# A change to a kernel

A Trainium2 kernel in Tile for eight cores. Each change is traced through the code before it is run; then its result is given, and at the end why.

## The reference

~~~python
import numpy as np
import jax
import jax.numpy as jnp
def _softmax(x, axis=-1):
    return jax.nn.softmax(x, axis=axis)
def _gelu(x):
    return jax.nn.gelu(x, approximate=True)
def _silu(x):
    return jax.nn.silu(x)
def _sigmoid(x):
    return jax.nn.sigmoid(x)
def _layernorm(x, axis=-1, eps=1e-05):
    m = jnp.mean(x, axis=axis, keepdims=True)
    v = jnp.var(x, axis=axis, keepdims=True)
    return (x - m) / jnp.sqrt(v + eps)
def _scatter_add(tgt, idx, src, axis=0):
    return tgt.at[idx].add(src)
def _segment_sum(src, seg, n):
    return jax.ops.segment_sum(src, seg, n)
kernel_name = 'mk_prb_d1_jaxref_r4_9d6eb3'
def setup_float32(seed: int=0):
    np.random.seed(seed)
    _w = jnp.asarray
    def _L0_attn_setup():
        import jax, jax.numpy as jnp
        import numpy as np
        N_HEAD = 16
        MA_K = 0.02
        LEAKY_SLOPE = 0.02
        NEG_INF = -1000000000.0
        def _heads(t, H):
            B, T, C = t.shape
            return t.reshape(B, T, H, C // H).transpose(0, 2, 1, 3)
        key = jax.random.key(0)
        k1, k2, k3, k4 = jax.random.split(key, 4)
        B, T, C = (2, 512, 256)
        x = jax.random.normal(k1, (B, T, C), dtype=jnp.float32)
        s = 1.0 / np.sqrt(C)
        W_attn = jax.random.normal(k2, (C, 2 * C), dtype=jnp.float32) * s
        W_k2 = jax.random.normal(k3, (C, C), dtype=jnp.float32) * s
        W_proj = jax.random.normal(k4, (C, C), dtype=jnp.float32) * s
        return {'x': x, 'W_attn': W_attn, 'W_k2': W_k2, 'W_proj': W_proj}
    _L0_attn_in = _L0_attn_setup()
    def _L0_ffn_setup():
        import jax, jax.numpy as jnp
        import numpy as np
        DIM = 256
        def _reference_tuple_inner(x, W_r, W_k, W_v, mu_r, mu_k):
            B, T, C = x.shape
            x_prev = jnp.concatenate([jnp.zeros((B, 1, C), x.dtype), x[:, :-1, :]], axis=1)
            xr = mu_r * x + (1.0 - mu_r) * x_prev
            xk = mu_k * x + (1.0 - mu_k) * x_prev
            r = jax.nn.sigmoid(jnp.einsum('btc,dc->btd', xr, W_r))
            k = jnp.einsum('btc,dc->btd', xk, W_k)
            k_act = jnp.square(jax.nn.relu(k))
            out = r * jnp.einsum('btc,dc->btd', k_act, W_v)
            new_state = x[:, -1, :]
            return (out, new_state)
        key = jax.random.key(0)
        ks = jax.random.split(key, 6)
        B, T, C = (8, 512, DIM)
        x = jax.random.normal(ks[0], (B, T, C), dtype=jnp.float32)
        s = 1.0 / np.sqrt(C)
        W_r = jax.random.uniform(ks[1], (C, C), jnp.float32, -s, s)
        W_k = jax.random.uniform(ks[2], (C, C), jnp.float32, -s, s)
        W_v = jax.random.uniform(ks[3], (C, C), jnp.float32, -s, s)
        mu_r = jax.random.uniform(ks[4], (C,), jnp.float32)
        mu_k = jax.random.uniform(ks[5], (C,), jnp.float32)
        return {'x': x, 'W_r': W_r, 'W_k': W_k, 'W_v': W_v, 'mu_r': mu_r, 'mu_k': mu_k}
    _L0_ffn_in = _L0_ffn_setup()
    _d = {'L0_attn_x': _L0_attn_in['x'], 'L0_attn_W_attn': _L0_attn_in['W_attn'], 'L0_attn_W_k2': _L0_attn_in['W_k2'], 'L0_attn_W_proj': _L0_attn_in['W_proj'], 'L0_ffn_W_r': _L0_ffn_in['W_r'], 'L0_ffn_W_k': _L0_ffn_in['W_k'], 'L0_ffn_W_v': _L0_ffn_in['W_v'], 'L0_ffn_mu_r': _L0_ffn_in['mu_r'], 'L0_ffn_mu_k': _L0_ffn_in['mu_k']}
    _x0 = _d['L0_attn_x']
    _d['L0_attn_x'] = jax.random.normal(jax.random.fold_in(jax.random.key(0), 1), (4, 2048, 256), dtype=_x0.dtype)
    del _x0
    return _d
def reference_float32(L0_attn_x, L0_attn_W_attn, L0_attn_W_k2, L0_attn_W_proj, L0_ffn_W_r, L0_ffn_W_k, L0_ffn_W_v, L0_ffn_mu_r, L0_ffn_mu_k):
    def _L0_attn_ref(x, W_attn, W_k2, W_proj):
        import jax, jax.numpy as jnp
        import numpy as np
        N_HEAD = 16
        MA_K = 0.02
        LEAKY_SLOPE = 0.02
        NEG_INF = -1000000000.0
        def _heads(t, H):
            B, T, C = t.shape
            return t.reshape(B, T, H, C // H).transpose(0, 2, 1, 3)
        B, T, C = x.shape
        H = N_HEAD
        d = C // H
        scale = 1.0 / jnp.sqrt(jnp.asarray(d, x.dtype))
        qk = x @ W_attn
        q, k = jnp.split(qk, 2, axis=-1)
        q = _heads(q, H)
        k = _heads(k, H)
        v = _heads(x, H)
        scores = jnp.einsum('bhtd,bhsd->bhts', q, k) * scale
        causal = jnp.tril(jnp.ones((T, T), dtype=bool))
        scores = jnp.where(causal, scores, NEG_INF)
        attn = jax.nn.softmax(scores, axis=-1)
        y = jnp.einsum('bhts,bhsd->bhtd', attn, v)
        e = v[:, :, 1:, :] - y[:, :, :-1, :]
        k2 = _heads(x[:, :-1, :] @ W_k2, H)
        q2 = q[:, :, 1:, :]
        qa = -jax.nn.leaky_relu(-q2 * scale, negative_slope=LEAKY_SLOPE)
        ka = jax.nn.sigmoid(MA_K * (k2 * scale))
        w = jnp.einsum('bhtd,bhsd->bhts', qa, ka)
        w = jnp.tril(w)
        y2 = jnp.einsum('bhts,bhsd->bhtd', w, e)
        y2 = jnp.concatenate([jnp.zeros_like(y2[:, :, :1, :]), y2], axis=2)
        def merge(t):
            return t.transpose(0, 2, 1, 3).reshape(B, T, C)
        return merge(y) @ W_proj + merge(y2) @ W_proj
    def _L0_ffn_ref(x, W_r, W_k, W_v, mu_r, mu_k):
        import jax, jax.numpy as jnp
        import numpy as np
        DIM = 256
        def _reference_tuple_inner(x, W_r, W_k, W_v, mu_r, mu_k):
            B, T, C = x.shape
            x_prev = jnp.concatenate([jnp.zeros((B, 1, C), x.dtype), x[:, :-1, :]], axis=1)
            xr = mu_r * x + (1.0 - mu_r) * x_prev
            xk = mu_k * x + (1.0 - mu_k) * x_prev
            r = jax.nn.sigmoid(jnp.einsum('btc,dc->btd', xr, W_r))
            k = jnp.einsum('btc,dc->btd', xk, W_k)
            k_act = jnp.square(jax.nn.relu(k))
            out = r * jnp.einsum('btc,dc->btd', k_act, W_v)
            new_state = x[:, -1, :]
            return (out, new_state)
        return _reference_tuple_inner(x, W_r, W_k, W_v, mu_r, mu_k)[0]
    x = L0_attn_x
    xn = _layernorm(x, axis=-1)
    x = x + _L0_attn_ref(xn, L0_attn_W_attn, L0_attn_W_k2, L0_attn_W_proj) + _L0_ffn_ref(xn, L0_ffn_W_r, L0_ffn_W_k, L0_ffn_W_v, L0_ffn_mu_r, L0_ffn_mu_k)
    return x
_drawn_inputs = setup_float32
def setup_float32(seed=0):
    import zlib
    import numpy as np
    out = dict(_drawn_inputs(seed))
    spreads = {}
    factors = {'L0_attn_W_k2': 64.0,
     'L0_ffn_W_r': 8.0,
     'L0_ffn_W_k': 8.0,
     'L0_ffn_W_v': 8.0,
     'L0_ffn_mu_r': 8.0,
     'L0_ffn_mu_k': 8.0,
     'L0_attn_W_attn': 8.0,
     'L0_attn_W_proj': 6.532}
    for name, (base, spread) in spreads.items():
        noise = np.random.default_rng([zlib.crc32(name.encode()), seed]).standard_normal(out[name].shape)
        drawn = base * np.exp(spread * noise) if base else spread * noise
        out[name] = jnp.asarray(drawn.astype(out[name].dtype))
    for name, factor in factors.items():
        out[name] = (out[name] * factor).astype(out[name].dtype)
    return out
def setup_inputs():
    return {k: jnp.asarray(v).astype(jnp.bfloat16) for k, v in setup_float32(0).items()}
def reference(**inputs):
    out = reference_float32(**{k: v.astype(jnp.float32) for k, v in inputs.items()})
    return jax.tree.map(lambda v: v.astype(jnp.bfloat16), out)
~~~

## The kernel

This version passes the check below. Parts that the changes do not touch are left out, as marked.

~~~python
import collections
import contextlib
import ml_dtypes
import numpy as np
from concourse import mybir
import concourse.bass as bass
from concourse.kernels.custom_comms.mesh import tile_mesh_allgather_device, tile_mesh_alltoall_device
AF = mybir.ActivationFunctionType
ALU = mybir.AluOpType
AX = mybir.AxisListType
BF = mybir.dt.bfloat16
F32 = mybir.dt.float32
RG = [list(range(8))]
NEG = -1.0e30
class Ring:
    def __init__(self, n=3):
        self.n, self.i, self.free, self.pend = n, 0, [0.0] * n, []
    def take(self):
        s = self.i % self.n
        self.i += 1
        self.pend.append(s)
        return s
    def at(self, d=0):
        return self.free[(self.i + d) % self.n]
    def done(self, t):
        for s in self.pend:
            self.free[s] = t
        self.pend = []
class Lane:
    def __init__(self):
        self.q = collections.deque()
        self.ready = 0.0
def input_shard_spec():
    return {}
def kernel(tc, ins, outs):
    nc = tc.nc
# ... lines 37 to 43 left out
    hf = pid % 2
    edge = np.ones((8, 16), np.float32)
    edge[0, 0:4] = 0.0
    edge_t = nc.inline_tensor(edge)
    bf = ml_dtypes.bfloat16
    r = np.arange(128)
    ident_t = nc.inline_tensor(np.eye(128, dtype=np.float32).astype(bf))
    pos = 32 * np.arange(4)[None, :, None] + (r % 32)[:, None, None]
    mlo_n = np.where(r[None, None, :] > pos, NEG, 0.0)
    mhi_n = np.where(r[None, None, :] < pos, NEG, 0.0)
    i32_n = ((r % 32)[:, None] == np.arange(32)[None, :]).astype(np.float32)
    mask_t = nc.inline_tensor(np.concatenate([mlo_n.reshape(128, 512), mhi_n.reshape(128, 512), i32_n], axis=1).astype(np.float32).astype(bf))
    kb_n = (r % 32 == 16).astype(np.float32)[:, None]
    sm_n = np.broadcast_to((r // 32)[:, None, None, None] == np.arange(4)[None, None, :, None], (128, 2, 4, 16)).reshape(128, 128)
    cf_t = nc.inline_tensor(np.concatenate([kb_n, sm_n.astype(np.float32)], axis=1).astype(np.float32))
    es = contextlib.ExitStack()
    with es:
        cst = es.enter_context(tc.sbuf_pool(name="cst", bufs=1))
        wk = es.enter_context(tc.sbuf_pool(name="wk", bufs=2))
        ptp = es.enter_context(tc.sbuf_pool(name="ptp", bufs=5))
        ps_m = es.enter_context(tc.psum_pool(name="ps_m", bufs=2))
        ps_e = es.enter_context(tc.psum_pool(name="ps_e", bufs=3))
        ps_v = es.enter_context(tc.psum_pool(name="ps_v", bufs=1))
        ring = Ring()
        def misc(shape, dt=F32):
            ring.take()
            return ps_e.tile(shape, dt, name="pe")
        xa = [cst.tile([128, 4, 256], BF, name=f"xa{k}") for k in range(4)]
        xv = [cst.tile([128, 4, 128], BF, name=f"xv{k}") for k in range(4)]
        wq_s = cst.tile([128, 2, 128], BF, name="wq_s")
        wk_s = cst.tile([128, 2, 128], BF, name="wk_s")
        wk2_s = cst.tile([128, 2, 128], BF, name="wk2_s")
        wp = cst.tile([128, 2, 256], BF, name="wp")
        def ld_x(k, eng):
            src = x[bass.ds(b, 1), 512 * k:512 * (k + 1), :].rearrange("o (i p) c -> p (o i) c", p=128)
            eng.dma_start(out=xa[k][:], in_=src)
        ident = cst.tile([128, 128], BF, name="ident")
        msk = cst.tile([128, 1056], BF, name="msk")
        cf = cst.tile([128, 129], F32, name="cf")
        ld_x(0, nc.sync)
        nc.sync.dma_start(out=ident[:], in_=ident_t[:, :])
        nc.sync.dma_start(out=cf[:], in_=cf_t[:, :])
        nc.scalar.dma_start(out=wk_s[:], in_=Wa[:, bass.ds(hf * 128 + 256, 128)].rearrange("(c p) n -> p c n", p=128))
        nc.scalar.dma_start(out=wq_s[:], in_=Wa[:, bass.ds(hf * 128, 128)].rearrange("(c p) n -> p c n", p=128))
        nc.scalar.dma_start(out=msk[:], in_=mask_t[:, :])
        nc.scalar.dma_start(out=wk2_s[:], in_=Wk2[:, bass.ds(hf * 128, 128)].rearrange("(c p) n -> p c n", p=128))
        for k in range(4):
# ... lines 91 to 96 left out
        for nm, W in (("r", Wr), ("k", Wk), ("v", Wv)):
            t = cst.tile([128, 2, 256], BF, name=f"wf_s{nm}")
            nc.sync.dma_start(out=t[:], in_=W[:, :].rearrange("(c p) n -> p c n", p=128))
            wf_s[nm] = t
        mu_s = cst.tile([128, 2, 2], BF, name="mu_s")
# ... lines 102 to 104 left out
        xo = cst.tile([128, 4, 2, 256], BF, name="xo")
# ... lines 106 to 108 left out
        xp = cst.tile([16, 256], BF, name="xp")
        nc.sync.dma_start(out=xp[0:4, :], in_=x[:, bass.ds((pid * 64 + 2047) % 2048, 1), :].rearrange("b o d -> (b o) d"))
        for k in range(1, 4):
            nc.sync.dma_start(out=xp[4 * k:4 * k + 4, :], in_=x[:, bass.ds(pid * 64 + (512 * k - 1), 1), :].rearrange("b o d -> (b o) d"))
        edge_s = cst.tile([16, 1], F32, name="edge_s")
        with nc.allow_non_contiguous_dma(reason="small"):
            nc.sync.dma_start(out=edge_s[:], in_=edge_t[bass.ds(pid, 1), :].rearrange("o p -> p o"))
        i32 = msk[:, 1024:1056]
        def mlo(g, q):
            return msk[32 * g:32 * g + 32, 128 * q:128 * q + 128]
        def mhi(g, q):
            return msk[32 * g:32 * g + 32, 512 + 128 * q:640 + 128 * q]
        kbias = cf[:, 0:1]
        smask = cf[:, 1:129]
        pads = {}
        for name in ("wkp", "wqp", "wk2p"):
            pads[name] = cst.tile([128, 2, 8, 32], BF, name=name)
            nc.vector.memset(pads[name][:], 0.0)
        wqp, wkp, wk2p = pads["wqp"], pads["wkp"], pads["wk2p"]
        def padw(dst, src):
            nc.vector.tensor_copy(dst[:, :, :, 0:16], src[:].rearrange("p c (h d) -> p c h d", d=16))
        mpad = cst.tile([128, 2, 8, 128], BF, name="mpad")
        nc.vector.memset(mpad[:], 0.0)
        phalf = cst.tile([128, 16], F32, name="phalf")
        nc.vector.memset(phalf[:], -0.5)
        vaug = [cst.tile([128, 4 * 8 * 17 + 32 - 17], BF, name=f"vaug{k}") for k in range(4)]
        for k in range(4):
            nc.gpsimd.memset(vaug[k][:, 16:544:17], 1.0)
            nc.gpsimd.memset(vaug[k][:, 544:], 0.0)
        vsh = cst.tile([128, 16, 128], BF, name="vsh")
        nc.gpsimd.memset(vsh[:, 15, :], 0.0)
        sbd = cst.tile([128, 4, 128], BF, name="sbd")
        qbd = [[cst.tile([128, 4, 512], BF, name=f"qbd{G}_{z}") for z in range(2)] for G in range(2)]
        for G in range(2):
            nc.gpsimd.memset(qbd[G][0][:], 0.0)
        ebt = [cst.tile([128, 128], BF, name=f"eb{i}") for i in range(2)]
        def late_memsets():
            for G in range(2):
                nc.gpsimd.memset(qbd[G][1][:], 0.0)
        def stats(src, n, parts, name):
            st = wk.tile([parts, n, 6], F32, name=name + "st")
            mv = cst.tile([parts, n, 2], F32, name=name + "mv")
            for i in range(n):
                nc.vector.bn_stats(st[:, i, :], src[:, i, :])
            for i in range(n):
                nc.vector.bn_aggr(mv[:, i, :], st[:, i, :])
            rs = cst.tile([parts, n], F32, name=name + "rs")
            nc.vector.tensor_scalar(rs[:], mv[:, :, 1], 1e-5, None, op0=ALU.add)
            nc.gpsimd.tensor_tensor(rs[:], rs[:], phalf[0:parts, 0:n], op=ALU.pow)
            return mv, rs
        xnT = [cst.tile([128, 2, 512], BF, name=f"xnT{k}") for k in range(4)]
        qT = [[cst.tile([128, 512], BF, name=f"qT{G}_{k}") for k in range(4)] for G in range(2)]
        qa = [[cst.tile([128, 512], BF, name=f"qa{G}_{k}") for k in range(4)] for G in range(2)]
        kT = [[cst.tile([128, 512], BF, name=f"kT{G}_{k}") for k in range(4)] for G in range(2)]
        kaT = [[cst.tile([128, 512], BF, name=f"kaT{G}_{k}") for k in range(4)] for G in range(2)]
        kat = [cst.tile([128, 4, 256], BF, name=f"kat{k}") for k in range(4)]
        vc = cst.tile([128, 16, 128], BF, name="vc")
        def prologue(k):
            mv, rs = stats(xa[k], 4, 128, f"ln{k}")
            if k == 0:
                padw(wkp, wk_s)
                padw(wqp, wq_s)
            xn = wk.tile([128, 4, 256], BF, name="xn")
            for i in range(4):
                nc.vector.tensor_scalar(xn[:, i, :], xa[k][:, i, :], mv[:, i, 0:1], rs[:, i:i + 1], op0=ALU.subtract, op1=ALU.mult)
                nc.gpsimd.tensor_scalar(vc[:, 4 * k + i, :], xv[k][:, i, :], mv[:, i, 0:1], rs[:, i:i + 1], op0=ALU.subtract, op1=ALU.mult)
            nc.gpsimd.tensor_copy(vaug[k][:, 0:544].rearrange("p (i h d) -> p i h d", i=4, h=8)[:, :, :, 0:16], vc[:, 4 * k:4 * k + 4, :].rearrange("p i (h d) -> p i h d", d=16))
            yield
            for c in range(2):
                tp = misc([128, 512], BF)
                for i in range(4):
                    nc.tensor.transpose(tp[:, 128 * i:128 * i + 128], xn[:, i, 128 * c:128 * c + 128], ident[:])
                if k == 0 and c == 0:
                    nc.vector.tensor_copy(xnT[k][:, c, :], tp[:])
                else:
                    nc.scalar.copy(xnT[k][:, c, :], tp[:])
                yield
            def proj(w, G):
                pq = misc([128, 512], F32)
                for c in range(2):
                    nc.tensor.matmul(pq[:], w[:, c, 4 * G:4 * G + 4, :].rearrange("p h d -> p (h d)"), xnT[k][:, c, :], start=(c == 0), stop=(c == 1))
                return pq
            for G in range(2):
                pk = proj(wkp, G)
                nc.scalar.activation(kT[G][k][:], pk[:], AF.Identity, bias=kbias)
                yield
                pq = proj(wqp, G)
                if k == 0:
                    nc.vector.tensor_copy(qT[G][k][:], pq[:])
                else:
                    nc.scalar.copy(qT[G][k][:], pq[:])
                nc.scalar.activation(qa[G][k][:], pq[:], AF.Relu, scale=-0.245)
                ql = wk.tile([128, 512], BF, name="ql")
                nc.gpsimd.tensor_scalar(ql[:], qT[G][k][:], -0.005, 0.0, op0=ALU.mult, op1=ALU.add)
                nc.gpsimd.tensor_tensor(qa[G][k][:], qa[G][k][:], ql[:], op=ALU.add)
                yield
        def prologue2(k):
            for G in range(2):
                pk = misc([128, 512], F32)
                for c in range(2):
                    nc.tensor.matmul(pk[:], wk2p[:, c, 4 * G:4 * G + 4, :].rearrange("p h d -> p (h d)"), xnT[k][:, c, :], start=(c == 0), stop=(c == 1))
                nc.scalar.activation(kaT[G][k][:], pk[:], AF.Tanh, scale=0.0025)
                nc.gpsimd.tensor_scalar(kaT[G][k][:], kaT[G][k][:], 0.5, 0.5, op0=ALU.mult, op1=ALU.add)
                yield
            for i2 in range(2):
                pk = misc([128, 2, 256], F32)
                for ii in range(2):
                    i = 2 * i2 + ii
                    for c in range(2):
                        nc.tensor.matmul(pk[:, ii, :], xnT[k][:, c, 128 * i:128 * i + 128], wk2p[:, c, :, :].rearrange("p h d -> p (h d)"), start=(c == 0), stop=(c == 1))
                nc.scalar.activation(kat[k][:, 2 * i2:2 * i2 + 2, :], pk[:], AF.Tanh, scale=0.0025)
                nc.gpsimd.tensor_scalar(kat[k][:, 2 * i2:2 * i2 + 2, :], kat[k][:, 2 * i2:2 * i2 + 2, :], 0.5, 0.5, op0=ALU.mult, op1=ALU.add)
                yield
        ysb = [cst.tile([128, 4, 128], BF, name=f"ysb{k}") for k in range(4)]
        def max_items(a, n, G):
            items = []
            for i in range(a, a + n):
                k, ii = i // 4, i % 4
                L = 128 * (i + 1)
                nch = (L + 511) // 512
                mpt = wk.tile([128, 4, 4], F32, name="mpt", bufs=4)
                for c in range(nch):
                    w = min(512, L - 512 * c)
                    for gp in range(2):
                        def pe(i=i, k=k, ii=ii, c=c, w=w, gp=gp, last=(c == nch - 1)):
                            pm = ps_m.tile([128, 2, 512], F32, name="pm")
                            for g2 in range(2):
                                g = 2 * gp + g2
                                nc.tensor.matmul(pm[:, g2, 0:w], qT[G][k][32 * g:32 * g + 32, 128 * ii:128 * ii + 128], kT[G][c][32 * g:32 * g + 32, 0:w], start=True, stop=True)
                            if last:
                                for q in range(4):
                                    for g2 in range(2):
                                        g = 2 * gp + g2
                                        nc.tensor.matmul(pm[:, g2, w - 128 + 32 * q:w - 96 + 32 * q], mhi(g, q), i32[32 * g:32 * g + 32, :], start=False, stop=True, skip_group_check=True)
                            return pm
                        def dve(pm, i=i, c=c, w=w, gp=gp, mpt=mpt, nch=nch):
                            nc.vector.tensor_reduce(mpt[:, 2 * gp:2 * gp + 2, c], pm[:, :, 0:w], axis=AX.X, op=ALU.max)
                            if c == nch - 1 and gp == 1:
                                dst = mpad[:, G, i % 8, :].rearrange("p (g z) -> p g z", z=32)[:, :, 16]
                                nc.vector.tensor_reduce(dst, mpt[:, :, 0:nch], axis=AX.X, op=ALU.max, negate=True)
                        items.append((gp, pe, dve, 85 + 2.08 * w, w))
            return items
        def qaug(a, n, G):
            k, o = a // 4, 128 * (a % 4)
            pq = misc([128, 128 * n], F32)
            for c in range(2):
                nc.tensor.matmul(pq[:], wqp[:, c, 4 * G:4 * G + 4, :].rearrange("p h d -> p (h d)"), xnT[k][:, c, o:o + 128 * n], start=(c == 0), stop=(c == 1))
            for ii in range(n):
                nc.tensor.matmul(pq[:, 128 * ii:128 * ii + 128], mpad[:, G, (a + ii) % 8, :], ident[:], start=False, stop=True, skip_group_check=True)
            qg = wk.tile([128, 512], BF, name="qg", bufs=3)
            nc.scalar.copy(qg[:, 0:128 * n], pq[:])
            return qg
        class ExpUnit:
            def __init__(self, a, n, G):
                self.a, self.n, self.G = a, n, G
                self.pv = None
                self.qg = None
                self.first = True
                segs = [(j, 0, n) for j in range(a)] + [(a + d, d, n - d) for d in range(n)]
                if n == 4:
                    segs[-2], segs[-1] = segs[-1], segs[-2]
                self.items = []
                cur, w = [], 0
                for (j, d, m) in segs:
                    if w + m > 4:
                        self.items.append(cur)
                        cur, w = [], 0
                    cur.append((j, d, m, w))
                    w += m
                self.items.append(cur)
                self.todo = [(st, gp) for st in range(len(self.items)) for gp in range(2)]
                self.left = len(self.todo)
                self.pts = {}
            def width(self, st):
                return 128 * sum(m for _, _, m, _ in self.items[st])
            def pick(self, gp):
                st = self.todo[0][0]
                for it in self.todo[0:2]:
                    if it[0] == st and it[1] != gp:
                        self.todo.remove(it)
                        return it
                return self.todo.pop(0)
            def kw(self, j, g):
                return kT[self.G][j // 4][32 * g:32 * g + 32, 128 * (j % 4):128 * (j % 4) + 128]
            def pe(self, st, gp):
                gs = (2 * gp, 2 * gp + 1)
                out = []
                for g in gs:
                    ring.take()
                    out.append(ps_e.tile([128, 512], F32, name="pe"))
                for p, g in zip(out, gs):
                    q = self.qg[32 * g:32 * g + 32, :]
                    for n, (j, d, m, w) in enumerate(self.items[st]):
                        nc.tensor.matmul(p[:, 128 * w:128 * (w + m)], self.kw(j, g), q[:, 128 * d:128 * (d + m)], start=(n == 0), stop=True, skip_group_check=n > 0)
                for (j, d, m, w) in self.items[st]:
                    if j >= self.a:
                        for q in range(4):
                            for p, g in zip(out, gs):
                                o = 128 * w + 32 * q
                                nc.tensor.matmul(p[:, o:o + 32], mlo(g, q), i32[32 * g:32 * g + 32, :], start=False, stop=True, skip_group_check=True)
                return out
            def act(self, st, gp, ps):
                if st not in self.pts:
                    self.pts[st] = ptp.tile([128, 4, 512], BF, name="pt")
                w = self.width(st)
                for g2 in range(2):
                    nc.scalar.activation(self.pts[st][:, 2 * gp + g2, 0:w], ps[g2][:, 0:w], AF.Exp, scale=0.25)
            def pvmm(self, st, gp):
                a, n, G, pt = self.a, self.n, self.G, self.pts[st]
                if self.pv is None:
                    self.pv = ps_v.tile([128, n, 4, 32], F32, name="pv")
                for g in (2 * gp, 2 * gp + 1):
                    for (j, d, m, w) in self.items[st]:
                        for ii in range(d, d + m):
                            o = 128 * (w + ii - d)
                            c = 17 * (8 * (j % 4) + 4 * G + g)
                            nc.tensor.matmul(self.pv[:, ii, g, :], pt[:, g, o:o + 128], vaug[j // 4][:, c:c + 32], start=self.first, stop=True, skip_group_check=True)
                            self.first = False
                self.left -= 1
                if self.left == 0:
                    k, o = a // 4, a % 4
                    rl = wk.tile([128, 4, 4, 1], F32, name="rl")
                    nc.vector.reciprocal(rl[:, 0:n], self.pv[:, :, :, 16:17])
                    nc.vector.tensor_tensor(ysb[k][:, o:o + n, 64 * G:64 * G + 64].rearrange("p i (g d) -> p i g d", d=16), self.pv[:, :, :, 0:16], rl[:, 0:n].to_broadcast([128, n, 4, 16]), op=ALU.mult)
                    return True
                return False
        sacc = [cst.tile([128, 128], F32, name=f"sacc{i}") for i in range(2)]
        zT = [cst.tile([128, 512], BF, name=f"zT{k}") for k in range(4)]
        ztok = [cst.tile([128, 4, 128], BF, name=f"ztok{z}") for z in range(2)]
        linw = {}
        def lin(i):
            k, ii = i // 4, i % 4
            while "v" not in done or ("p2", k) not in done:
                yield 0, 0, 0, 1000
            if ii == 0:
                for G in range(2):
                    for g in range(4):
                        nc.gpsimd.tensor_copy(qbd[G][k % 2][32 * g:32 * g + 32, g, :], qa[G][k][32 * g:32 * g + 32, :])
                yield 0, 0, 0, 5000 if k == 0 else 0
            eb = ebt[i % 2]
            nc.gpsimd.tensor_tensor(eb[:], ysb[k][:, ii, :], vsh[:, i, :], op=ALU.subtract)
            wts = []
            for G in range(2):
                pw = misc([128, 4, 128], F32)
                nc.tensor.matmul(pw[:], kaT[G][k][:, 128 * ii:128 * ii + 128], qbd[G][k % 2][:, :, 128 * ii:128 * ii + 128], start=True, stop=True)
                wt = wk.tile([128, 4, 128], BF, name="wt", bufs=4)
                nc.scalar.copy(wt[:], pw[:])
                nc.gpsimd.affine_select(out=wt[:], in_=wt[:], compare_op=ALU.is_ge, fill=0.0, base=-1, pattern=[[0, 4], [1, 128]], channel_multiplier=-1)
                wts.append(wt)
                yield 260, 478, 0, 0
            if i < 15:
                pst = misc([128, 2, 64], F32)
                for G in range(2):
                    nc.tensor.matmul(pst[:, G, :], kat[k][:, ii, 128 * G:128 * G + 128], eb[:, 64 * G:64 * G + 64], start=(G == 0), stop=True, skip_group_check=True)
                sa = sacc[i % 2]
                if i == 0:
                    nc.scalar.copy(sa[:], pst[:].rearrange("p g d -> p (g d)"))
                else:
                    sd = wk.tile([128, 128], F32, name="sd")
                    nc.scalar.copy(sd[:], pst[:].rearrange("p g d -> p (g d)"))
                    nc.gpsimd.tensor_tensor(sa[:], sd[:], sacc[(i - 1) % 2][:], op=ALU.add)
                nc.gpsimd.tensor_tensor(sbd[:, i % 4, :], sa[:], smask, op=ALU.mult)
            linw[i] = (eb, wts)
            yield 120, 160, 0, 400
            if i % 2 == 1 or i >= 14:
                for i2 in ((i - 1, i) if i % 2 == 1 else ()):
                    lin_z(i2)
                    yield 450, 160, 0, 0
                if i % 4 == 3:
                    tp = misc([128, 512], BF)
                    for i2 in range(4):
                        nc.tensor.transpose(tp[:, 128 * i2:128 * i2 + 128], ztok[k % 2][:, i2, :], ident[:])
                    nc.scalar.copy(zT[k][:], tp[:])
                    fin = Lane()
# ... lines 383 to 385 left out
        def lin_z(i):
            k, ii = i // 4, i % 4
            eb, wts = linw.pop(i)
            pz = misc([128, 128], F32)
            nc.tensor.matmul(pz[:], ident[:], ysb[k][:, ii, :], start=True, stop=True)
            if i > 0:
                for G in range(2):
                    nc.tensor.matmul(pz[:, 64 * G:64 * G + 64], qa[G][k][:, 128 * ii:128 * ii + 128], sbd[:, (i - 1) % 4, 64 * G:64 * G + 64], start=False, stop=True, skip_group_check=True)
            for h in range(8):
                nc.tensor.matmul(pz[:, 16 * h:16 * h + 16], wts[h // 4][:, h % 4, :], eb[:, 16 * h:16 * h + 16], start=False, stop=True, skip_group_check=True)
            nc.scalar.copy(ztok[k % 2][:, ii, :], pz[:])
        R = cst.tile([128, 8, 256], F32, name="R")
        def ffn():
            mu_f = cst.tile([128, 2, 2], F32, name="mu_f")
            mu1 = cst.tile([128, 2, 2], F32, name="mu1")
# ... lines 401 to 403 left out
            for nm in ("r", "k", "v"):
# ... lines 405 to 408 left out
                if nm == "v":
                    t = cst.tile([128, 2, 256], BF, name="wvT")
                    nc.scalar.mul(t[:], tp[:], 0.5)
                    wT["v"] = t
                else:
                    z = 0 if nm == "r" else 1
                    a = cst.tile([128, 2, 2, 256], BF, name=f"w{nm}T")
# ... lines 416 to 424 left out
            xof_n = cst.tile([128, 8, 256], BF, name="xof_n")
            for i in range(8):
                nc.vector.tensor_scalar(xof_n[:, i, :], xof[:, i, :], mv[:, i, 0:1], rs[:, i:i + 1], op0=ALU.subtract, op1=ALU.mult)
            xp_n = cst.tile([16, 256], BF, name="xp_n")
            nc.vector.tensor_scalar(xp_n[:], xp[:], mvp[:, 0, 0:1], rsp[:, 0:1], op0=ALU.subtract, op1=ALU.mult)
            xT = cst.tile([128, 2, 16, 64], BF, name="xT")
            xpT = cst.tile([128, 2, 16, 64], BF, name="xpT")
# ... lines 432 to 443 left out
            kact = cst.tile([128, 2, 1024], BF, name="kact")
            for dd in range(2):
                for q in range(2):
# ... lines 447 to 452 left out
                    rk = wk.tile([128, 512], BF, name="rk")
# ... lines 454 to 456 left out
            for i2 in range(4):
# ... lines 458 to 465 left out
                th = wk.tile([128, 2, 256], F32, name="th", bufs=1)
# ... lines 467 to 476 left out
        zr = [cst.tile([128, 8, 64], BF, name=f"zr{k}") for k in range(4)]
        osb = [cst.tile([128, 2, 256], BF, name=f"osb{k}") for k in range(4)]
        every = [wk.tile([128, 8, 512], BF, name="every", bufs=1) for k in range(4)]
# ... lines 480 to 501 left out
        units = [(a, 4, G) for a in (0, 4, 8) for G in range(2)] + [(a, 2, G) for a in (12, 14) for G in range(2)]
        done = set()
        pro, linl, ffnl = Lane(), Lane(), Lane()
        lanes = [pro, linl, ffnl]
        def task(gen, tag):
            for c in gen:
                yield c
            done.add(tag)
        def vshift():
            nc.gpsimd.dma_start(out=vsh[0:127, :, :], in_=vc[1:128, :, :])
            nc.gpsimd.dma_start(out=vsh[127:128, 0:15, :], in_=vc[0:1, 1:16, :])
            padw(wk2p, wk2_s)
            late_memsets()
            yield 0, 0, 150, 0
        SEM = 190.0
        GHZ = 1.95
# ... lines 518 to 523 left out
        m = M()
        def row_mm(g, cols, wait):
            t = max(m.pe, m.rg[g], wait)
            if not m.row:
                t = max(t, max(m.rg)) + 109
                m.row = True
            m.pe = t
            m.rg[g] = t + cols / GHZ
            return m.rg[g]
        def full_mm(dur, wait):
            t = max(m.pe, max(m.rg), wait) + (109 if m.row else 0)
            m.row = False
            m.pe = t + dur
            m.rg = [m.pe] * 4
            return m.pe
        def step(lane):
            while lane.q:
                w = ring.at()
                try:
                    c = next(lane.q[0])
                except StopIteration:
                    lane.q.popleft()
                    continue
                if c is None:
                    c = (430, 478, 0, 0)
                pe, act, dve, dly = c
                if pe:
                    e = full_mm(pe, w + SEM)
                else:
                    e = m.pe
                fin = e + SEM
                if act:
                    m.act = max(m.act, e + SEM) + act
                    fin = m.act
                if dve:
                    m.dve = max(m.dve, e + SEM) + dve
                    fin = max(fin, m.dve)
                ring.done(fin)
                lane.ready = fin + SEM + dly
                return True
            return False
        with tc.manual_schedule(engines={mybir.EngineType.PE, mybir.EngineType.Activation, mybir.EngineType.DVE}):
            for _ in prologue(0):
                pass
            ring.done(0.0)
            for k in range(1, 4):
                pro.q.append(task(prologue(k), ("p", k)))
            pro.q.append(task(vshift(), "v"))
            for k in range(4):
                pro.q.append(task(prologue2(k), ("p2", k)))
            ffnl.q.append(task(ffn(), "ffn"))
            ui = 0
            maxq = collections.deque()
            expq = collections.deque(ExpUnit(a, n, G) for a, n, G in units)
            maxdone = {}
            cur = None
            pvq = collections.deque()
            while True:
                lanes = [l for l in lanes if l.q or l in (pro, linl)]
                if not (ui < len(units) or maxq or expq or cur or pvq or any(l.q for l in lanes)):
                    break
                if not maxq and ui < len(units):
                    a, n, G = units[ui]
                    if a % 4 == 0 and G == 0 and a > 0:
                        while ("p", a // 4) not in done:
                            step(pro)
                    its = max_items(a, n, G)
                    for z, it in enumerate(its):
                        maxq.append((it, (a, G) if z == len(its) - 1 else None))
                    ui += 1
                if cur is None and expq and expq[0].qg is not None:
                    cur = expq.popleft()
                cand = []
                now = m.pe
                if maxq:
                    w = max(now, m.pm[m.pmi] + SEM)
                    if not m.row:
                        w = max(w, max(m.rg)) + 109
                    cand.append((w - now - 0.5 * max(0.0, now + 1300 - m.dve), "max"))
                if cur is not None:
                    w = max(now, ring.at(0) + SEM, ring.at(1) + SEM - 250, cur.rdy)
                    if not m.row:
                        w = max(w, max(m.rg)) + 109
                    cand.append((w - now - 0.5 * max(0.0, now + 1300 - m.act), "exp"))
                for u in ([] if cur is None else []) + list(expq)[0:1]:
                    r = maxdone.get((u.a, u.G))
                    if u.qg is None and r is not None:
                        w = max(now, max(m.rg), ring.at(0) + SEM, r) + (109 if m.row else 0)
                        cand.append((w - now - 500, "qaug"))
                if pvq:
                    w = max(now, max(m.rg), pvq[0][0]) + (109 if m.row else 0)
                    np_ = len(pvq)
                    cand.append((w - now + 300 - 150 * np_ - (2000 if np_ >= 7 else 0), "pv"))
                for z, l in enumerate(lanes):
                    if not l.q:
                        continue
                    w = max(now, max(m.rg), ring.at(0) + SEM, l.ready) + (109 if m.row else 0)
                    back = max(0.0, m.act - now - 900) + (250 if l is ffnl else 150)
                    cand.append((w - now + back - 60 * len(l.q), z))
                cost, what = min(cand, key=lambda c: c[0])
                if what == "max":
                    it, tag = maxq.popleft()
                    pm = it[1]()
                    gp, w = it[0], it[4]
                    e = 0.0
                    for g in (2 * gp, 2 * gp + 1):
                        e = max(e, row_mm(g, w + 60, m.pm[m.pmi] + SEM))
                    it[2](pm)
                    m.dve = max(m.dve, e + SEM) + it[3]
                    m.pm[m.pmi] = m.dve
                    m.pmi ^= 1
                    lastgp = gp
                    if tag:
                        maxdone[tag] = m.dve + 300
                elif what == "exp":
                    st, gp = cur.pick(lastgp)
                    f = [ring.at(0), ring.at(1)]
                    ps = cur.pe(st, gp)
                    w = cur.width(st)
                    sl = list(ring.pend)
                    ring.pend = []
                    for z in range(2):
                        e = row_mm(2 * gp + z, w + (130 if st * 4 >= cur.a else 0), f[z] + SEM)
                        m.act = max(m.act, e + SEM) + 51 + 0.833 * w
                        ring.free[sl[z]] = m.act
                    cur.act(st, gp, ps)
                    pvq.append((m.act + SEM, cur, (st, gp)))
                    if not cur.todo:
                        cur = None
                elif what == "qaug":
                    u = expq[0]
                    w = ring.at()
                    u.qg = qaug(u.a, u.n, u.G)
                    e = full_mm(500, w + SEM)
                    m.act = max(m.act, e + SEM) + 51 + 107 * u.n
                    ring.done(m.act)
                    u.rdy = m.act + SEM
                elif what == "pv":
                    for _ in range(2):
                        if not pvq or pvq[0][0] > m.pe + 300:
                            if _:
                                break
# ... lines 666 to 676 left out
~~~

## The check

Each version is built for the chip and then run in the instruction-level simulator with its race detector on. The run must end, and the outputs must be finite and agree with the reference within bounds. A version can fail by a data race, a semaphore race, a deadlock, NaN or inf, wrong values, a read of memory that it has not written, or a refusal by the build. The simulator fills memory that was never written with NaN and refuses most reads of bytes that still belong to an earlier tile. Tile gives a tile its slot at its first write; tiles of one tag take their slots in the order in which the code first writes them, while other ready work may be reordered; a deadlock over slots is found when the kernel is built. The race detector takes semaphore waits and drains, with what follows from them, as order. Queue order serves between TensorE's matmuls and transposes, except in the row-tile case below; on another engine it does not order a compute instruction's write after an earlier compute instruction's read, whatever the distance. It also counts as data races, when nothing orders them, two engines on one PSUM bank and 32-partition quadrant, reads included; two matmuls from different row tiles of one tiling mode into one bank and quadrant; and two Pool instructions in which different Q7 cores both read or both write the same 16 partitions, the cores being counted from each operand's start partition. A wait on an engine's compute instruction covers its earlier compute instructions. Most reads of SBUF or PSUM bytes last written under another tensor's name are refused, padding included.

## Change 1, to the kernel above

~~~diff
--- before.py
+++ after.py
@@ -50,9 +50,9 @@
     ident_t = nc.inline_tensor(np.eye(128, dtype=np.float32).astype(bf))
     pos = 32 * np.arange(4)[None, :, None] + (r % 32)[:, None, None]
     mlo_n = np.where(r[None, None, :] > pos, NEG, 0.0)
-    mhi_n = np.where(r[None, None, :] < pos, NEG, 0.0)
+    mfull_n = np.where(r[None, :] > r[:, None], NEG, 0.0)
     i32_n = ((r % 32)[:, None] == np.arange(32)[None, :]).astype(np.float32)
-    mask_t = nc.inline_tensor(np.concatenate([mlo_n.reshape(128, 512), mhi_n.reshape(128, 512), i32_n], axis=1).astype(np.float32).astype(bf))
+    mask_t = nc.inline_tensor(np.concatenate([mlo_n.reshape(128, 512), mfull_n, i32_n], axis=1).astype(np.float32).astype(bf))
     kb_n = (r % 32 == 16).astype(np.float32)[:, None]
     sm_n = np.broadcast_to((r // 32)[:, None, None, None] == np.arange(4)[None, None, :, None], (128, 2, 4, 16)).reshape(128, 128)
     cf_t = nc.inline_tensor(np.concatenate([kb_n, sm_n.astype(np.float32)], axis=1).astype(np.float32))
@@ -78,7 +78,7 @@
             src = x[bass.ds(b, 1), 512 * k:512 * (k + 1), :].rearrange("o (i p) c -> p (o i) c", p=128)
             eng.dma_start(out=xa[k][:], in_=src)
         ident = cst.tile([128, 128], BF, name="ident")
-        msk = cst.tile([128, 1056], BF, name="msk")
+        msk = cst.tile([128, 672], BF, name="msk")
         cf = cst.tile([128, 129], F32, name="cf")
         ld_x(0, nc.sync)
         nc.sync.dma_start(out=ident[:], in_=ident_t[:, :])
@@ -113,11 +113,10 @@
         edge_s = cst.tile([16, 1], F32, name="edge_s")
         with nc.allow_non_contiguous_dma(reason="small"):
             nc.sync.dma_start(out=edge_s[:], in_=edge_t[bass.ds(pid, 1), :].rearrange("o p -> p o"))
-        i32 = msk[:, 1024:1056]
+        i32 = msk[:, 640:672]
+        mfull = msk[:, 512:640]
         def mlo(g, q):
             return msk[32 * g:32 * g + 32, 128 * q:128 * q + 128]
-        def mhi(g, q):
-            return msk[32 * g:32 * g + 32, 512 + 128 * q:640 + 128 * q]
         kbias = cf[:, 0:1]
         smask = cf[:, 1:129]
         pads = {}
@@ -138,13 +137,14 @@
         vsh = cst.tile([128, 16, 128], BF, name="vsh")
         nc.gpsimd.memset(vsh[:, 15, :], 0.0)
         sbd = cst.tile([128, 4, 128], BF, name="sbd")
-        qbd = [[cst.tile([128, 4, 512], BF, name=f"qbd{G}_{z}") for z in range(2)] for G in range(2)]
+        qbd = [cst.tile([128, 4, 512], BF, name=f"qbd{G}") for G in range(2)]
+        qbm = [cst.tile([128, 4, 512], BF, name=f"qbm{G}") for G in range(2)]
         for G in range(2):
-            nc.gpsimd.memset(qbd[G][0][:], 0.0)
+            nc.gpsimd.memset(qbm[G][:], 0.0)
         ebt = [cst.tile([128, 128], BF, name=f"eb{i}") for i in range(2)]
         def late_memsets():
             for G in range(2):
-                nc.gpsimd.memset(qbd[G][1][:], 0.0)
+                nc.gpsimd.memset(qbd[G][:], 0.0)
         def stats(src, n, parts, name):
             st = wk.tile([parts, n, 6], F32, name=name + "st")
             mv = cst.tile([parts, n, 2], F32, name=name + "mv")
@@ -220,6 +220,14 @@
                 nc.gpsimd.tensor_scalar(kat[k][:, 2 * i2:2 * i2 + 2, :], kat[k][:, 2 * i2:2 * i2 + 2, :], 0.5, 0.5, op0=ALU.mult, op1=ALU.add)
                 yield
         ysb = [cst.tile([128, 4, 128], BF, name=f"ysb{k}") for k in range(4)]
+        qbmd = set()
+        def fill_qbm(k, G):
+            if (k, G) in qbmd:
+                return
+            qbmd.add((k, G))
+            eng = nc.vector if k == 0 else nc.gpsimd
+            for g in range(4):
+                eng.tensor_copy(qbm[G][32 * g:32 * g + 32, g, :], qT[G][k][32 * g:32 * g + 32, :])
         def max_items(a, n, G):
             items = []
             for i in range(a, a + n):
@@ -229,24 +237,23 @@
                 mpt = wk.tile([128, 4, 4], F32, name="mpt", bufs=4)
                 for c in range(nch):
                     w = min(512, L - 512 * c)
-                    for gp in range(2):
-                        def pe(i=i, k=k, ii=ii, c=c, w=w, gp=gp, last=(c == nch - 1)):
-                            pm = ps_m.tile([128, 2, 512], F32, name="pm")
-                            for g2 in range(2):
-                                g = 2 * gp + g2
-                                nc.tensor.matmul(pm[:, g2, 0:w], qT[G][k][32 * g:32 * g + 32, 128 * ii:128 * ii + 128], kT[G][c][32 * g:32 * g + 32, 0:w], start=True, stop=True)
+                    hs = [range(4)] if w <= 256 else [range(0, 2), range(2, 4)]
+                    for gs in hs:
+                        last = c == nch - 1
+                        def pe(k=k, ii=ii, c=c, w=w, gs=gs, last=last):
+                            pm = ps_m.tile([128, len(gs), 1024 // len(gs)], F32, name="pm")
+                            for n2, g in enumerate(gs):
+                                nc.tensor.matmul(pm[:, n2, 0:w], qbm[G][:, g, 128 * ii:128 * ii + 128], kT[G][c][:, 0:w], start=True, stop=True)
                             if last:
-                                for q in range(4):
-                                    for g2 in range(2):
-                                        g = 2 * gp + g2
-                                        nc.tensor.matmul(pm[:, g2, w - 128 + 32 * q:w - 96 + 32 * q], mhi(g, q), i32[32 * g:32 * g + 32, :], start=False, stop=True, skip_group_check=True)
+                                for n2, g in enumerate(gs):
+                                    nc.tensor.matmul(pm[:, n2, w - 128:w], ident[:], mfull, start=False, stop=True, skip_group_check=True)
                             return pm
-                        def dve(pm, i=i, c=c, w=w, gp=gp, mpt=mpt, nch=nch):
-                            nc.vector.tensor_reduce(mpt[:, 2 * gp:2 * gp + 2, c], pm[:, :, 0:w], axis=AX.X, op=ALU.max)
-                            if c == nch - 1 and gp == 1:
+                        def dve(pm, i=i, c=c, w=w, gs=gs, mpt=mpt, nch=nch, last=last):
+                            nc.vector.tensor_reduce(mpt[:, gs[0]:gs[-1] + 1, c], pm[:, :, 0:w], axis=AX.X, op=ALU.max)
+                            if last and gs[-1] == 3:
                                 dst = mpad[:, G, i % 8, :].rearrange("p (g z) -> p g z", z=32)[:, :, 16]
                                 nc.vector.tensor_reduce(dst, mpt[:, :, 0:nch], axis=AX.X, op=ALU.max, negate=True)
-                        items.append((gp, pe, dve, 85 + 2.08 * w, w))
+                        items.append((gs, pe, dve, 85 + 1.042 * w * len(gs), len(gs) * (w + 128 * last)))
             return items
         def qaug(a, n, G):
             k, o = a // 4, 128 * (a % 4)
@@ -343,14 +350,14 @@
             if ii == 0:
                 for G in range(2):
                     for g in range(4):
-                        nc.gpsimd.tensor_copy(qbd[G][k % 2][32 * g:32 * g + 32, g, :], qa[G][k][32 * g:32 * g + 32, :])
+                        nc.gpsimd.tensor_copy(qbd[G][32 * g:32 * g + 32, g, :], qa[G][k][32 * g:32 * g + 32, :])
                 yield 0, 0, 0, 5000 if k == 0 else 0
             eb = ebt[i % 2]
             nc.gpsimd.tensor_tensor(eb[:], ysb[k][:, ii, :], vsh[:, i, :], op=ALU.subtract)
             wts = []
             for G in range(2):
                 pw = misc([128, 4, 128], F32)
-                nc.tensor.matmul(pw[:], kaT[G][k][:, 128 * ii:128 * ii + 128], qbd[G][k % 2][:, :, 128 * ii:128 * ii + 128], start=True, stop=True)
+                nc.tensor.matmul(pw[:], kaT[G][k][:, 128 * ii:128 * ii + 128], qbd[G][:, :, 128 * ii:128 * ii + 128], start=True, stop=True)
                 wt = wk.tile([128, 4, 128], BF, name="wt", bufs=4)
                 nc.scalar.copy(wt[:], pw[:])
                 nc.gpsimd.affine_select(out=wt[:], in_=wt[:], compare_op=ALU.is_ge, fill=0.0, base=-1, pattern=[[0, 4], [1, 128]], channel_multiplier=-1)
@@ -559,9 +566,11 @@
                     m.dve = max(m.dve, e + SEM) + dve
                     fin = max(fin, m.dve)
                 ring.done(fin)
-                lane.ready = fin + SEM + dly
+                lane.ready = fin + SEM + dly if pe or act or dve else max(lane.ready, e) + dly
                 return True
             return False
+        done.add(("p", 0))
+        turns = 0
         with tc.manual_schedule(engines={mybir.EngineType.PE, mybir.EngineType.Activation, mybir.EngineType.DVE}):
             for _ in prologue(0):
                 pass
@@ -587,18 +596,21 @@
                     if a % 4 == 0 and G == 0 and a > 0:
                         while ("p", a // 4) not in done:
                             step(pro)
+                    fill_qbm(a // 4, G)
                     its = max_items(a, n, G)
+                    if ui + 1 < len(units) and ("p", units[ui + 1][0] // 4) in done:
+                        fill_qbm(units[ui + 1][0] // 4, units[ui + 1][2])
                     for z, it in enumerate(its):
                         maxq.append((it, (a, G) if z == len(its) - 1 else None))
                     ui += 1
                 if cur is None and expq and expq[0].qg is not None:
                     cur = expq.popleft()
                 cand = []
+                turns += 1
+                assert turns < 5000
                 now = m.pe
                 if maxq:
-                    w = max(now, m.pm[m.pmi] + SEM)
-                    if not m.row:
-                        w = max(w, max(m.rg)) + 109
+                    w = max(now, max(m.rg), m.pm[m.pmi] + SEM) + (109 if m.row else 0)
                     cand.append((w - now - 0.5 * max(0.0, now + 1300 - m.dve), "max"))
                 if cur is not None:
                     w = max(now, ring.at(0) + SEM, ring.at(1) + SEM - 250, cur.rdy)
@@ -618,25 +630,21 @@
                     if not l.q:
                         continue
                     w = max(now, max(m.rg), ring.at(0) + SEM, l.ready) + (109 if m.row else 0)
-                    back = max(0.0, m.act - now - 900) + (250 if l is ffnl else 150)
-                    cand.append((w - now + back - 60 * len(l.q), z))
+                    back = max(0.0, m.act - now - 1500) + (250 if l is ffnl else 0 if l is pro else 100) - (80 * len(l.q) if l is linl else 0)
+                    cand.append((w - now + back, z))
                 cost, what = min(cand, key=lambda c: c[0])
                 if what == "max":
                     it, tag = maxq.popleft()
                     pm = it[1]()
-                    gp, w = it[0], it[4]
-                    e = 0.0
-                    for g in (2 * gp, 2 * gp + 1):
-                        e = max(e, row_mm(g, w + 60, m.pm[m.pmi] + SEM))
+                    e = full_mm(it[4] / GHZ, m.pm[m.pmi] + SEM)
                     it[2](pm)
                     m.dve = max(m.dve, e + SEM) + it[3]
                     m.pm[m.pmi] = m.dve
                     m.pmi ^= 1
-                    lastgp = gp
                     if tag:
                         maxdone[tag] = m.dve + 300
                 elif what == "exp":
-                    st, gp = cur.pick(lastgp)
+                    st, gp = cur.pick(None)
                     f = [ring.at(0), ring.at(1)]
                     ps = cur.pe(st, gp)
                     w = cur.width(st)
~~~

### Trace

1. The hunks in order.
 - Constants: `mhi_n` [1..,4,128] becomes `mfull_n` [128,128]; `mask_t` and `msk` go from 1056 to 672 columns; `i32` moves to 640:672 and `mfull` is 512:640.
 - `qbd` falls from two buffers per G to one. `qbm[G]` [128,4,512] BF is new, zeroed on Pool early; `qbd` is now zeroed in `late_memsets`.
 - `fill_qbm(k, G)` is new, on DVE for k=0 and Pool otherwise.
 - `max_items`: heads are packed as `[range(4)]` if w<=256, else in pairs; `pm` has shape [128, len(gs), 1024//len(gs)]; matmuls have K=128; one mask matmul runs per head.
 - `lin`: index `[k % 2]` is dropped.
 - Scheduler: `lane.ready`, `done.add(("p", 0))`, `turns`, candidate costs, `full_mm` for max, `pick(None)`.

2. Mask columns: 512 + 128 + 32 = 672, which matches `msk` and `i32 = msk[:, 640:672]`. `mfull_n[p, r]` is NEG where r > p. `nc.tensor.matmul(pm[...], ident[:], mfull, ...)` gives ident.T @ mfull = mfull, with query on the partition and key on the column. Keys later than the query get NEG, and 0 × -1e30 stays finite. `mlo` keeps columns 0:512. This hunk is consistent.

3. Does the block-diagonal product give the same scores? `qbm[G][:, g, ...]` holds rows 32g..32g+31 of `qT` and zeros elsewhere, and `kT[G][c][:, 0:w]` is written in all 128 rows by the Identity activation. Row 16 of each head in `kT` is 1 from `kbias`, but row 16 of `qT` is 0 because `wqp` is padded with zeros. The product is q·k for head g alone, as before.

4. Who writes `qbm` before its reads? The Pool memset, then `fill_qbm(0, 0)` copies on DVE after `prologue(0)` has written `qT[G][0]`. Refill timing: unit 0 is (0,4,0), and its trip fills (0,0) and looks ahead to (0,1), another tile. Unit 1 is (0,4,1); its look-ahead is (1,0), which overwrites `qbm[0]` only once `maxq` was empty, so every item of unit 0 has been emitted. For the last units, (14,2,0) finds (3,0) in `qbmd` and returns. Tile orders the write after TensorE's reads. No stale data is met.

5. Pool cores: the `fill_qbm` copies start at partition 32g and read `qT[G][k]`, which the `ql` `tensor_scalar` also read over 128 partitions. Can the two be open together? The `qa` `tensor_tensor` that follows `ql` reads it, so it waits on it on the same queue; a copy behind that add is behind that wait. The Trainium skill says consecutive Pool instructions are no barrier between the Q7 cores. Pool is not in the manual engine set, so the order is likely rather than proven. A small residue remains.

6. `qbd` single: the `lin` calls run in sequence in one lane, so the k=1 copies are traced after the last `pw` matmul of k=0, and the dependency serialises them. The memset is traced in `vshift` before `"v"` enters `done`, and `lin` waits on `"v" not in done`. SBUF: four [128,4,512] tiles before and four now, and `msk` shrinks by 768 bytes per partition.

7. PSUM budget: `pm` is 4 × 256 × 4 = 4096 bytes or 2 × 512 × 4 = 4096 bytes, so two banks by two bufs is 4; `ps_e` 3, `ps_v` 1, total 8. Unchanged.

8. Now the written bits of `pm`. With w=128 (i=0, c=0), `gs` is range(4) and heads lie at columns 0, 256, 512 and 768. Heads 0 and 1 share the first bank, heads 2 and 3 the second. In the old shape [128,2,512], each head owned a bank.
 The sequence is: head 0 `start=True` writes 0:128 and sets its bits. Head 1 `start=True` writes 256:384 of the same bank. The Trainium skill's PSUM page states that a first matmul clears the bits of the whole 2 KiB bank on the quadrants it writes, leaving the data. Head 0's bits are now clear. Head 2 and head 3 repeat this in the second bank.

9. Does anything accumulate onto head 0 afterwards? Yes: `nc.tensor.matmul(pm[:, n2, w - 128:w], ident[:], mfull, start=False, ...)` runs after all four score matmuls. For n2=0 the bits are clear, so it overwrites: the diagonal block becomes 0 on and below the diagonal and -1e30 above. For n2=1 the bits are set and it adds correctly. So heads 0 and 2 of each G lose their diagonal scores; heads 1 and 3 are right.

10. Other trips: i=1, w=256: columns 128:256 of heads 0 and 2 are overwritten, 0:128 survive. i=2, w=384: pairs, 512 columns each, one bank per head, correct. i=4, c=1, w=128 repeats the fault in that chunk. i=15, c=3, w=512 is correct. So i=0 is the plainest case: the row maximum of heads 0 and 2 is exactly 0.

11. Does a wrong maximum matter, since softmax cancels any shift? `mpad` receives -max, `qaug` adds it into row 16 of `qg`, and `act` computes `Exp` with `scale=0.25` with no further guard. For i=0 that is exp(0.25·q·k). `W_attn` is 8/16 × normal, over 256 normalised inputs, so q and k have a spread near 8. Their product over 16 dims has a spread near 8·8·4 = 256, or 64 after 0.25.
 fp32 exp overflows near 88. A row with about 100 visible keys has its largest exponent near 2.5 × 64 = 160, so inf is written to `pt`. Then `pv` holds inf, `reciprocal` of the inf sum is 0, and inf × 0 in the `ysb` multiply is NaN. Early rows whose only scores lie below about -88 underflow instead, giving a zero sum.

12. Remaining places. `pick(None)`: `it[1] != None` is always true, so the first entry is taken. `turns < 5000`: an idle `lin` adds 1000 to `lane.ready` on each trip, so other candidates win; no endless loop appears. `e` is set on both branches of `step`. `mpt[:, gs[0]:gs[-1] + 1, c]` covers all four heads either way, and `gs[-1] == 3` fires after both pairs.

13. Weighing: the bit clearing of step 8 is fixed by TensorE's program order and occurs on any schedule. The Pool read pairing of step 5 is only a possibility. The values involved exceed fp32's exponent range in many rows, so the forecast is inf and NaN in the softmax rather than merely wrong finite numbers.

Verdict before the run: it produces NaN or inf (chance of passing: 3 in 100).

### Result

The version produced NaN or inf.

~~~text
concourse.bass_interp.WorkerFailure: Worker process crashed during simulation: 1 (exit code 1), 2 (exit code 1), 3 (exit code 1), 4 (exit code 1), 5 (exit code 1), 6 (exit code 1), 7 (exit code 1), 8 (exit code 1)
Worker 1 raised bass_rust.NonfiniteError: dt.float32@pe_484_set:[[512, 128], [1, 512]]_acted has 641 nonfinite elements, 0.97808837890625%
(The other workers' errors are in this exception's `raised`, and on stderr.)
~~~

## Trying a fix

Steps 8 to 11 found it: heads 0 and 2 lose their diagonal scores, so the shift in row 16 is wrong. The message's 641 nonfinite elements, 0.978% of 128 x 512, belong to `pe_484`'s `_acted` result, most likely an `Exp` output of `ps_e`.

~~~diff
--- before.py
+++ after.py
@@ -245,6 +245,5 @@
                             for n2, g in enumerate(gs):
                                 nc.tensor.matmul(pm[:, n2, 0:w], qbm[G][:, g, 128 * ii:128 * ii + 128], kT[G][c][:, 0:w], start=True, stop=True)
-                            if last:
-                                for n2, g in enumerate(gs):
+                                if last:
                                     nc.tensor.matmul(pm[:, n2, w - 128:w], ident[:], mfull, start=False, stop=True, skip_group_check=True)
                             return pm
~~~

Each mask matmul now directly follows its own head's score matmul, while that head's bits are set, so it adds. The next head's `start=True` clears only bits; finished data stays, as in `prologue2`. Both matmuls use all 128 rows, so no row-tile race appears, and PSUM stays at eight banks. The remaining risk is the Pool read pair of step 5, which the first fault could have hidden. Chance of passing: 86 in 100.

The patched version passed the check.

The pass confirms the cause: only the place of the mask matmul changed. The patch cures the fault. Each head's mask now adds before the next `start=True`, with no added wait and no further `skip_group_check=True`; the four-head packing stays, and nothing of the change is given up. The Pool copies and lane costs passed with it but were not tested alone, and the patched version was not run on a chip.

## Why change 1 failed

The rule comes from the Trainium skill's PSUM page: a matmul with `first_mm` clears the written bits of the whole 2 KiB bank on the quadrants it writes, and a later matmul without it overwrites where the bit is clear. Before the change each head had a bank of its own.

A chip would be harmed too: that page measured the clearing on trn2 silicon, with wrong numbers and no error raised (not run here).

The trace in hindsight. The forecast was right. Steps 8 and 9 decided it, and step 11 carried it to the overflow of `Exp`. The message stops at the activation's output, so step 11's later links, the reciprocal and inf × 0, are not shown by the run. The patched version keeps the Pool copies of `fill_qbm`, the single `qbd` and the new lane costs, and passes; this settles the loop question in step 12, and the residue in step 5 for the checker only. Step 6's "run in sequence in one lane" rested on left-out lines, since no printed line queues `lin`.

To carry over. When a change packs several `start=True` matmul groups into one PSUM bank and quadrant, check whether an earlier group is accumulated onto after a later group's `start=True`.
